# A change to a kernel

A Trainium2 kernel in raw Bass. Each change is traced through the code before it is run; then its result is given, and at the end why.

## The inputs

From the reference program:

~~~python
kernel_name = 'mk_cond_seq_d4_seqx_r4_77bd22'
~~~

The reference program's inputs, by name, type and shape:

~~~text
x: float32 [32, 256, 288]
cond_1152: float32 [32, 288]
L0_cond_w_mod: float32 [288, 1728]
L0_cond_b_mod: float32 [1728]
L0_cond_w_qkv: float32 [288, 864]
L0_cond_b_qkv: float32 [864]
L0_cond_g_q: float32 [18]
L0_cond_g_k: float32 [18]
L0_cond_w_proj: float32 [288, 288]
L0_cond_b_proj: float32 [288]
L0_cond_w1: float32 [288, 1152]
L0_cond_b1: float32 [1152]
L0_cond_w2: float32 [1152, 288]
L0_cond_b2: float32 [288]
L1_cond_qkv_w: float32 [288, 864]
L1_cond_qkv_b: float32 [864]
L1_cond_out_w: float32 [288, 288]
L1_cond_out_b: float32 [288]
L1_cond_w1: float32 [288, 1152]
L1_cond_b1: float32 [1152]
L1_cond_w2: float32 [1152, 288]
L1_cond_b2: float32 [288]
L1_cond_ada_w: float32 [288, 1728]
L1_cond_ada_b: float32 [1728]
L2_cond_w_qkv: float32 [288, 864]
L2_cond_b_qkv: float32 [864]
L2_cond_w_proj: float32 [288, 288]
L2_cond_b_proj: float32 [288]
L2_cond_qn_g: float32 [18]
L2_cond_qn_b: float32 [18]
L2_cond_kn_g: float32 [18]
L2_cond_kn_b: float32 [18]
L2_cond_w1: float32 [288, 1152]
L2_cond_b1: float32 [1152]
L2_cond_w2: float32 [1152, 288]
L2_cond_b2: float32 [288]
L2_cond_w_ada: float32 [288, 1728]
L2_cond_b_ada: float32 [1728]
L3_cond_P: float32 [288, 64]
L3_cond_W: float32 [2016, 288]
L3_cond_b: float32 [2016]
~~~

## The kernel

This version passes the check below. Parts that the changes do not touch are left out, as marked.

~~~python
from contextlib import ExitStack
import numpy as np
import concourse.bass as bass
from concourse import mybir
F32 = mybir.dt.float32
F32R = mybir.dt.float32r
I32 = mybir.dt.int32
ALU = mybir.AluOpType
ACT = mybir.ActivationFunctionType
AX = mybir.AxisListType
B, T, D = 32, 256, 288
H, HD = 16, 18
F = 4 * D
LAYERS = 3
P = 128
NT = T // P
KC, KP = 3, 96
FULL = 2
# ... lines 19 to 22 left out
PAIRS = H // 2
# ... lines 24 to 29 left out
PER_RUN = dict(
# ... lines 31 to 33 left out
    a_pr=2, a_prd=2, a_xa=16, a_x1=2, a_warm=2,
# ... lines 35 to 40 left out
def build(nc, t):
    with ExitStack() as ctx:
# ... lines 43 to 49 left out
        def wait(eng, name, run, k):
            value = upto(name, run, k)
            if not (isinstance(value, int) and value <= 0):
                eng.wait_ge(s[name], value)
        S = ps("S", [P, 4, 512])
        ABANK = [ps("A0", [P, 512]), ps("A1", [P, 512])]
        MBANK = [ps("M0", [P, 512]), ps("M1", [P, 512])]
# ... lines 57 to 66 left out
        wqkv = [sb(f"wqkv_{h}", [P, FULL, 3 * D], F32R) for h in ("hi", "lo")] + [sb("wqkv_mix", [P, 3 * D], F32R)]
        wo = [sb(f"wo_{h}", [P, FULL, D], F32R) for h in ("hi", "lo")] + [sb("wo_mix", [P, D], F32R)]
        w1 = [sb(f"w1_{h}", [P, FULL, F], F32R) for h in ("hi", "lo")] + [sb("w1_mix", [P, F], F32R)]
        w2 = [sb(f"w2_{h}", [P, FM, D], F32R) for h in ("hi", "lo")]
# ... lines 71 to 77 left out
        amod = sb("amod", [P, 6])
        oraw = sb("oraw", [P, 4, T])
        xf = sb("xf", [P, KC, T])
# ... lines 81 to 89 left out
        oh, ol = (sb(f"o_{h}", [P, FULL, T], F32R) for h in ("hi", "lo"))
# ... lines 91 to 138 left out
        w_lo = sem("w_lo")
        v_in = [sem("v_in0"), sem("v_in1")]
        v_hi = sem("v_hi")
        v_lo = sem("v_lo")
        p_in = sem("p_in")
# ... lines 144 to 160 left out
        NCH = 2 * KC
# ... lines 162 to 175 left out
        def high_a(act, layer):
            act.wait_ge(w_in, 16 * NCH * (layer + 1))
            for c, (_, to) in enumerate(a_chunks(layer)):
                if c < KC and QK_EPS[layer] is not None:
                    act.wait_ge(w_mean, (layer // 2) * KC + c + 1)
                act.activation(to[0], arrive[c], ACT.Identity).then_inc(w_hi, 1)
        def high_m(act, layer, cs):
            for c in cs:
                _, rows, cols, to = m_chunks(layer)[c]
                act.wait_ge(v_in[c % V_RING], 16 * (layer * NCH // V_RING + c // V_RING + 1))
                act.activation(to[0], vst[c % V_RING][0:rows, 0:cols], ACT.Identity).then_inc(v_hi, 1)
# ... lines 187 to 192 left out
        def low_m(pool, layer, cs):
# ... lines 194 to 212 left out
        def low_a(dve, layer):
            dve.wait_ge(w_in, 16 * NCH * (layer + 1))
# ... lines 215 to 218 left out
            for c, (_, to) in enumerate(a_chunks(layer)):
                dve.wait_ge(w_hi, layer * NCH + c + 1)
                if c % KC == FULL:
                    low_mix(dve, to[1], arrive[c]).then_inc(w_lo, 1)
                else:
                    dve.tensor_tensor(to[1], arrive[c], to[0].bitcast(F32), ALU.subtract).then_inc(w_lo, 1)
        def constant_wait(eng):
            eng.nop(nofuse=True)
        steps = [0]
        par = 0
        for layer in range(LAYERS):
# ... lines 230 to 236 stand in the diff
            w = t[layer]
            def qk_run(n):
                return n - B if layer == 2 else n
            def wait_normed(eng, n):
                if eps is None:
                    wait(eng, "a_qkvd", n, 4)
# ... lines 243 to 259 stand in the diff
            if rot:
                parameter_loads += [(bet[:, 0:HD], w["bq"].partition_broadcast(P)), (bet[:, HD:2 * HD], w["bk"].partition_broadcast(P))]
            par += len(parameter_loads)
            with ExitStack() as lc:
                block = lc.enter_context(nc.Block())
                @block.sync
                def _(sp):
                    def load_x(n):
                        wait(sp, "a_xn", n, 0)
                        sp.dma_start(xld[:, :, :], src[n - first].rearrange("(t p) d -> p t d", p=P)).then_inc(s["a_x"], 16)
                    def load_xa(n):
                        wait(sp, "a_x1", n, 0)
                        if isinstance(n, int) and n == first:
                            sp.wait_ge(w_lo, NCH * (layer + 1))
                        sp.dma_start(xa[:, :, :], src[n - first].rearrange("(t p) d -> p t d", p=P)).then_inc(s["a_xa"], 16)
                    def load_gA(n):
                        wait(sp, "a_x1", n, 0)
                        sp.dma_start(gA[:, :], gates[layer, n - first, 0:D].partition_broadcast(P)).then_inc(s["a_g"], 16)
# ... lines 278 to 283 stand in the diff
                    def store(n):
                        if rot:
                            wait(sp, "r_x3", n - first, 2)
# ... lines 287 to 307 stand in the diff
                        sp.dma_start(to, ap).then_inc(p_in, 16)
                    load_m(sp, layer, range(V_RING))
                    slots(sp, slot)
                    sp.wait_ge(s["m_out"], upto("m_out", last, 0))
                @block.gpsimd
                def _(pool):
# ... lines 314 to 328 left out
                    def A_mod(n, layer, first):
                        wait(pool, "a_xf", n, 0)
                        pool.tensor_copy(amod[:, :], modT[:, layer, 0:6, bass.ds(n - first, 1)].rearrange("p c b -> p (c b)")).then_inc(s["a_mod"], 1)
                    def M_mod(n):
                        wait(pool, "m_xf", n, 0)
                        pool.tensor_copy(mmod[:, :], modT[:, layer, 6:12, bass.ds(n - first, 1)].rearrange("p c b -> p (c b)")).then_inc(s["m_mod"], 1)
                    def A_rstd(n):
# ... lines 336 to 341 left out
                    def M_rstd(n):
# ... lines 343 to 352 left out
                    def A_xh(n):
# ... lines 354 to 360 left out
                    def M_xh(n):
                        wait(pool, "m_h", n, 0)
                        for c in range(KC):
# ... lines 364 to 366 left out
                            pool.tensor_scalar(to, of, 1.0, 0.0, ALU.mult, ALU.add).then_inc(s["m_xh"], 1)
                    def A_v(n):
                        wait(pool, "a_pv", n, 0)
                        wait(pool, "a_qkvd", n, 6)
                        constant_wait(pool)
                        for i in range(NT):
                            pool.tensor_copy(V[:, i, :, 1:1 + HD], vraw[:, i, :].rearrange("p (h d) -> p h d", h=H)).then_inc(s["a_v"], 1)
                    def M_residual(n):
                        wait(pool, "m_g", n, 16)
                        wait(pool, "m_x2", n, 0)
# ... lines 377 to 379 left out
                        pool.tensor_tensor(xb[:, :, :], x1[:, :, :], gbM[:, :].unsqueeze(1).broadcast_to([P, NT, D]), ALU.add).then_inc(s["m_xb"], 1)
                    def M_hh(n, f):
                        wait(pool, "m_y", n, 0)
                        wait(pool, "m_hf", n, f + 1)
                        m = min(2, FM - 2 * f)
# ... lines 385 to 410 stand in the diff
                @block.scalar
                def _(act):
                    if layer == 0:
                        high_a(act, layer)
                    act.wait_ge(p_in, 16 * par)
                    def M_xf(n):
                        wait(act, "m_mod", n, 1)
                        wait(act, "m_hl", n, 0)
                        if rot:
                            wait(act, "r_z", n - first, 0)
                        for c in range(KC):
                            if c != 1:
                                wait(act, "m_xT", n, c // 2 + 1)
# ... lines 424 to 429 stand in the diff
                            wait(act, "m_xl", n, 1)
                        if f >= 2:
                            wait(act, "m_hl", n, f - 1)
                        c = T * min(2, FM - 2 * f)
                        act.activation(hf[:, f % 2, 0:c], MBANK[f % 2][:, 0:c], ACT.Gelu if rot else ACT.Gelu_apprx_tanh).then_inc(s["m_hf"], 1)
                    def A_qkv(n, f):
                        if f == 0:
                            if eps is None:
# ... lines 438 to 443 left out
                        i, part = (f // 2, f % 2) if f < 4 else (f - 4, 2)
# ... lines 445 to 453 left out
                    def A_square(n):
                        wait(act, "a_qkvd", n, 4)
                        wait(act, "a_pv", n - 1, 0)
                        wait(act, "a_hs", qk_run(n), 0)
                        act.activation(sq, qk[:, :, :].rearrange("p t c -> p (t c)"), ACT.Square).then_inc(s["a_sq"], 1)
# ... lines 459 to 466 left out
                    def load_table(n, i, function):
                        wait(act, "a_warm", n, i)
                        act.activation(warm[:, i:i + 1], mhalf[:, 0:1], function).then_inc(s["a_warm"], 1)
                    def A_exp(n, p, g, h):
# ... lines 471 to 474 left out
                        wait(act, "a_S", n, PAIRS + g + 1)
                        act.activation(pT[:, g % 2, 2 * h:2 * h + 2, :], S[:, 2 * h:2 * h + 2, :], ACT.Exp, scale=float(HD) ** -0.5).then_inc(s["a_ex"], 1)
                    def A_ohi(n):
                        wait(act, "a_nT", n, 1)
                        act.activation(oh.rearrange("p m c -> p (m c)"), ABANK[0][:, :], ACT.Identity).then_inc(s["a_oh"], 1)
                        wait(act, "a_nT", n, 2)
                        act.activation(om[0:KP, :], ABANK[1][0:KP, 0:T], ACT.Identity).then_inc(s["a_oh"], 1)
                    def R_x(n):
                        b = n - first
                        wait(act, "r_T", b, 1)
                        act.activation(xf2[0:KP, 0:2, :].rearrange("p m c -> p (m c)"), MBANK[1][0:KP, :], ACT.Identity).then_inc(s["r_x"], 1)
                        wait(act, "r_T", b, 2)
                        act.activation(xf2[0:KP, 2, :], MBANK[0][0:KP, 0:T], ACT.Identity).then_inc(s["r_x"], 1)
                    def R_z(n):
                        wait(act, "r_z", n - first, 1)
                        act.activation(zT[:, :], MBANK[1][0:ROT, 0:T], ACT.Identity).then_inc(s["r_zs"], 1)
# ... lines 491 to 535 stand in the diff
                    STEPS_X = 1
                    STEPS_P = 0 if eps is None else 14 if rot else 13
                    STEPS_A = 1
                    STEPS_M = 2
                    base = steps[0]
                    state = {}
                    def own(op):
                        op.then_inc(dve_step, 1)
                        state["k"] += 1
                        dve.wait_ge(dve_step, state["from"] + state["k"])
                    def parameters():
                        dve.wait_ge(p_in, 16 * par)
# ... lines 548 to 550 left out
                    def A_stats(n):
# ... lines 552 to 569 left out
                    def A_norm(n):
                        wait(dve, "a_st", n, 1)
                        wait(dve, "a_xT", n, 0)
# ... lines 573 to 577 left out
                    def M_norm(n):
                        wait(dve, "m_st", n, 1)
                        wait(dve, "m_xT", n, 0)
                        wait(dve, "m_rs", n, 1)
                        for i in range(NT):
# ... lines 583 to 597 stand in the diff
                    def A_xl(n):
                        wait(dve, "a_qkv", n, 0)
                        wait(dve, "a_xh", n, 2)
                        low_x(xf, xh[:, :, :], xl[:, :, :], xm).then_inc(s["a_xl"], 1)
                    def M_xl(n):
                        wait(dve, "m_h", n, 0)
                        wait(dve, "m_xh", n, 3)
                        low_x(xf2, xh2[:, :, :], xl2[:, :, :], xm2).then_inc(s["m_xl"], 1)
                    heads = qk[:, :, :].rearrange("p t c -> p (t c)").rearrange("p (g d) -> p g d", d=HD)
                    def A_heads_sum(n):
                        wait(dve, "a_sq", qk_run(n), 1)
                        op = dve.tensor_reduce(nv[:, :], sq.rearrange("p (g d) -> p g d", d=HD), AX.X, ALU.add)
                        op.then_inc(s["a_hs"], 1)
                        wait(dve, "a_hs", qk_run(n), 1)
                    def A_heads_rstd(n):
# ... lines 613 to 619 left out
                    def A_heads_norm(n, m):
                        wait(dve, "a_T", n, 0)
                        by_head = qk.rearrange("p t (x h d) -> p t x h d", x=2, d=HD)
                        scale = ny[:, :].rearrange("p (t x h) -> p t x h", t=NT, x=2)
# ... lines 624 to 630 left out
                        if rot:
                            for j in range(NT):
                                part = qk[:, j, 0:2 * D].rearrange("p (x h d) -> p x h d", h=H, d=HD)
# ... lines 634 to 644 left out
                    def A_lo(n, f):
                        for x, (bank, done, hi) in enumerate(((S[:, 2 * f, :], "a_qlo", "a_qhi"), (S[:, 2 * f + 1, :], "a_klo", "a_khi"))):
                            wait(dve, hi, n, f + 1)
                            t = (qT, kT)[x]
                            dve.tensor_tensor(t[:, 1, 2 * f:2 * f + 2, :].rearrange("p m c -> p (m c)"), bank,
                                              t[:, 0, 2 * f:2 * f + 2, :].rearrange("p m c -> p (m c)").bitcast(F32), ALU.subtract).then_inc(s[done], 1)
                    def M_hl(n, f):
                        wait(dve, "m_hh", n, f + 1)
                        m = min(2, FM - 2 * f)
                        dve.tensor_tensor(hl[:, 2 * f:2 * f + m, :].rearrange("p m c -> p (m c)"), hf[:, f % 2, 0:m * T],
                                          hh[:, 2 * f:2 * f + m, :].rearrange("p m c -> p (m c)").bitcast(F32),
                                          ALU.subtract).then_inc(s["m_hl"], 1)
                    def A_max(n, p):
# ... lines 658 to 663 left out
                    def A_negmax(n):
                        wait(dve, "a_nmT", n, 0)
                        wait(dve, "a_mx", n, PAIRS)
                        dve.tensor_scalar(nm4[:, :, :, 0:H], mx[:, :, :, :].rearrange("p q a t -> p t (q a)").unsqueeze(2).broadcast_to([P, NT, 4, H]),
                                          -1.0, None, ALU.mult).then_inc(s["a_nm"], 1)
# ... lines 669 to 692 left out
                    def A_x1(n):
# ... lines 694 to 698 left out
                        for i in range(NT):
                            wait(dve, "a_pr", n, i + 1)
                            dve.tensor_tensor(x1[:, i, :], ABANK[i][:, 0:D], gA[:, :], ALU.mult).then_inc(s["a_prd"], 1)
                            wait(dve, "a_prd", n, i + 1)
                            dve.tensor_tensor(x1[:, i, :], x1[:, i, :], xa[:, i, :], ALU.add).then_inc(s["a_x1"], 1)
# ... lines 704 to 706 left out
                    def M_x2(n, i):
# ... lines 708 to 711 left out
                        own(dve.tensor_tensor(xo[:, i, :], MBANK[1 - i][:, 0:D], gM[:, :], ALU.mult))
                        dve.tensor_tensor(xo[:, i, :], xo[:, i, :], xb[:, i, :], ALU.add).then_inc(s["m_x2"], 1)
                    def R_x3(n):
                        wait(dve, "m_x2", n, 2)
                        wait(dve, "r_T", n - first, 2)
# ... lines 717 to 727 stand in the diff
                        state["k"] = 0
                        if p is not None and a is None and layer == 0:
# ... lines 730 to 802 stand in the diff
                def _(pe):
                    def products(x, w):
                        hi, lo, mix = x
                        w_hi, w_lo, w_mix = w
                        return ([(hi[:, k, :], w_hi[:, k, :]) for k in range(FULL)] + [(hi[:, k, :], w_lo[:, k, :]) for k in range(FULL)]
                                + [(lo[:, k, :], w_hi[:, k, :]) for k in range(FULL)] + [(mix[0:MIX, :], w_mix[0:MIX, :])])
# ... lines 809 to 813 left out
                    def turn_chunk(x, bank, i, c):
                        of = x[:, i, c * P:min((c + 1) * P, WIDE)]
                        return pe.transpose(bank[0:KP if c == FULL else P, (c % 2) * T + i * P:(c % 2) * T + (i + 1) * P], of, ident[:, :])
                    def turn3(x, banks, done, run):
                        for c in range(KC):
                            for i in range(NT):
# ... lines 820 to 831 stand in the diff
                            for i in range(NT):
                                op = turn_chunk(xn, MBANK[1], i, c)
                        op.then_inc(s["a_xT"], 1)
                    def A_qkv(n, f):
                        if f == 0:
                            wait(pe, "a_xl", n, 1)
# ... lines 838 to 841 left out
                        i, part = (f // 2, f % 2) if f < 4 else (f - 4, 2)
                        tokens(ABANK[f % 2][:, 0:D], (xh, xl, xm), wqkv, i, slice(part * D, (part + 1) * D)).then_inc(s["a_qkv"], 1)
# ... lines 844 to 849 left out
                    def A_turn_qk(n):
# ... lines 851 to 855 left out
                    def A_scores(n, p):
# ... lines 857 to 868 left out
                    def A_turn_max(n, p):
# ... lines 870 to 876 left out
                    def A_scoresT(n, g):
# ... lines 878 to 892 left out
                    def A_pv(n, g):
# ... lines 894 to 902 left out
                    def A_turn_o(n):
# ... lines 904 to 909 left out
                    def A_turn_n(n):
                        wait(pe, "a_on", n, 4)
                        turn3(on, ABANK, "a_nT", n)
                    def A_proj(n):
# ... lines 914 to 921 stand in the diff
                        wait(pe, "m_xn", n, 2)
                        turn3(xn2, MBANK, "m_xT", n)
                    def M_up_part(n, m, terms):
                        f, i = divmod(m, 2)
                        every = products((xh2, xl2, xm2), w1)
                        for j in terms:
                            of, by = every[j]
                            if m == 0 and j < FULL:
                                wait(pe, "m_xh", n, j + 1)
                            if m == 0 and j == 2 * FULL:
# ... lines 932 to 937 left out
                    def M_up_first(n):
# ... lines 939 to 946 left out
                    def M_up(n, f):
                        wait(pe, "m_hf", n, f - 1)
                        for m in range(2 * f, min(2 * f + 2, FM)):
                            M_up_part(n, m, HIGH + LOW)
                    DOWN = [(j, k) for ks_ in (range(6), range(6, FM)) for j in range(2) for k in ks_] + [(2, k) for k in range(FM)]
                    def M_down(n, i, lo, hi):
# ... lines 953 to 967 left out
                    def R_turn(n, p=None):
# ... lines 969 to 977 left out
                    def R_z(n):
                        wait(pe, "r_x", n - first, 2)
                        for k in range(KC):
                            op = pe.matmul(MBANK[1][0:ROT, 0:T], U[:, k, :], xf2[0:KP, k, :], start=(k == 0), stop=(k == KC - 1))
                        op.then_inc(s["r_z"], 1)
                    def R_y(n):
                        wait(pe, "r_zs", n - first, 1)
                        wait(pe, "r_e", n - first, 16)
                        constant_wait(pe)
                        pe.matmul(MBANK[0][0:ROT, 0:T], eb[:, :], zT[:, :], start=True, stop=True).then_inc(s["r_y"], 1)
                    def R_out(n):
# ... lines 989 to 1078 stand in the diff
    with ExitStack() as ctx:
        def sb(name, shape, dt=F32):
            return ctx.enter_context(nc.sbuf_tensor(name, shape, dt))
        cT = sb("cT", [KP, KC, B])
        sT = sb("sT", [KP, KC, B])
        wmod = sb("wmod", [KP, 2, KC, 6 * D])
        bmodT = sb("bmodT", [P, LAYERS, 12])
        bgate = sb("bgate", [B, LAYERS, 2 * D])
        grow = sb("grow", [B, 2 * D])
        WJ = 16
        wr = sb("wr", [KP, KC, 2, WJ, ROT])
# ... lines 1090 to 1100 left out
        after = sb("after", [P, ROT])
# ... lines 1102 to 1234 left out
        def _(dve):
# ... lines 1236 to 1282 left out
            for c in range(NJ):
# ... lines 1284 to 1292 left out
                part = Bm[:, :, c * WJ:(c + 1) * WJ]
# ... lines 1294 to 1405 left out
def kernel(**inputs):
# ... lines 1407 to 1419 left out
    for i, names in enumerate(_LAYER):
        p = f"L{i}_cond_"
        t[i] = {}
        for k, name in names.items():
# ... lines 1424 to 1431 left out
            else:
                t[i][k] = give(f"L{i}_{k}", a)
                if k in ("wqkv", "wo", "w1"):
                    bias = np.asarray(inputs[p + names["b" + k[1:]]]).reshape(1, -1)
# ... lines 1436 to 1449 left out
~~~

## The check

Each version is built for the chip and then run in the instruction-level simulator with its race detector on. The run must end, and the outputs must be finite and agree with the reference within bounds. A version can fail by a data race, a semaphore race, a deadlock, NaN or inf, wrong values, a read of memory that it has not written, or a refusal by the build. The simulator fills memory that was never written with NaN and refuses most reads of bytes that still belong to an earlier tile.

## Change 1, to the kernel above

~~~diff
--- before.py
+++ after.py
@@ -230,7 +230,7 @@
             first, last = layer * B, layer * B + B
             src = t["x"] if layer == 0 else mid[layer - 1]
             dst = t["out"] if layer == LAYERS - 1 else mid[layer]
-            start = first + 2
+            start = first + 3
             rot = layer == LAYERS - 1
             eps = QK_EPS[layer]
             early = (0,) if eps is None else (0, 1)
@@ -243,17 +243,17 @@
                 else:
                     wait(eng, "a_nrm", qk_run(n), 1)
             def slots(eng, slot):
-                slot(None, None, None, first)
-                slot(None, None, first, first + 1)
-                slot(first, None, first + 1, first + 2)
-                slot(first + 1, first, first + 2, first + 3)
+                slot(None, None, None, None, first)
+                slot(None, None, None, first, first + 1)
+                slot(first, None, None, first + 1, first + 2)
+                slot(first + 1, first, None, first + 2, first + 3)
+                slot(first + 2, first + 1, first, first + 3, first + 4)
                 with eng.Fori(start, last - 2) as n:
-                    slot(n, n - 1, n + 1, n + 2)
-                slot(last - 2, last - 3, last - 1, None)
-                slot(last - 1, last - 2, None, None)
-                slot(None, last - 1, None, None)
-            def opened(a):
-                return min(a + 2, last) if isinstance(a, int) else a + 2
+                    slot(n, n - 1, n - 2, n + 1, n + 2)
+                slot(last - 2, last - 3, last - 4, last - 1, None)
+                slot(last - 1, last - 2, last - 3, None, None)
+                slot(None, last - 1, last - 2, None, None)
+                slot(None, None, last - 1, None, None)
             parameter_loads = [(b2[:, :], w["b2"].partition_broadcast(P))]
             if eps is not None:
                 parameter_loads += [(gam[:, 0:HD], w["gq"].partition_broadcast(P)), (gam[:, HD:2 * HD], w["gk"].partition_broadcast(P))]
@@ -278,6 +278,7 @@
                     def load_gM(n):
                         wait(sp, "m_x2", n, 0)
                         sp.dma_start(gM[:, :], gates[layer, n - first, D:2 * D].partition_broadcast(P)).then_inc(s["m_g"], 16)
+                    def load_e(n):
                         if rot:
                             wait(sp, "r_y", n - first, 0)
                             sp.dma_start(eb[:, :], expm[n - first]).then_inc(s["r_e"], 16)
@@ -287,21 +288,23 @@
                         else:
                             wait(sp, "m_x2", n, 2)
                         sp.dma_start(dst[n - first].rearrange("(t p) d -> p t d", p=P), xo[:, :, :]).then_inc(s["m_out"], 16)
-                    def slot(a, m, p, nxt):
+                    def slot(a, m, d, p, nxt):
                         if a is None and m is not None and layer < LAYERS - 1:
                             wait(sp, "a_x1", last, 0)
                             load_a(sp, layer + 1)
+                        if nxt is not None:
+                            load_x(nxt)
                         if a is not None:
                             load_gA(a)
                             load_xa(a)
-                        if nxt is not None:
-                            load_x(nxt)
                         if m is not None:
                             load_gM(m)
+                        if rot and d is not None:
+                            load_e(d)
                         if a is not None and m is None:
                             load_m(sp, layer, range(V_RING, NCH))
-                        if m is not None:
-                            store(m)
+                        if d is not None:
+                            store(d)
                     if layer == 0:
                         load_a(sp, layer)
                     for to, ap in parameter_loads:
@@ -385,26 +388,31 @@
                         constant_wait(pool)
                         pool.tensor_scalar(hh[:, 2 * f:2 * f + m, :].rearrange("p m c -> p (m c)"), hf[:, f % 2, 0:m * T],
                                            1.0, 0.0, ALU.mult, ALU.add).then_inc(s["m_hh"], 1)
-                    def slot(a, m, p, nxt):
+                    def slot(a, m, d, p, nxt):
                         if nxt is not None and p is None and layer == 0:
                             constants()
-                        if m is not None:
-                            M_mod(m)
-                            M_rstd(m)
                         if a is not None and m is None:
                             pool.wait_ge(p_in, 16 * par)
                             low_m(pool, layer, range(NCH))
                         if m is not None:
+                            M_mod(m)
+                        if nxt is not None:
+                            A_mod(nxt, layer, first)
+                        if m is not None:
+                            M_rstd(m)
+                        if nxt is not None:
+                            A_rstd(nxt)
+                            A_xh(nxt)
+                        if m is not None and not rot:
                             M_xh(m)
+                        if p is not None:
+                            A_v(p)
+                        if m is not None:
                             M_residual(m)
+                            if rot:
+                                M_xh(m)
                             for f in range(5):
                                 M_hh(m, f)
-                        if nxt is not None:
-                            A_mod(nxt, layer, first)
-                            A_rstd(nxt)
-                            A_xh(nxt)
-                        if p is not None:
-                            A_v(p)
                     if layer == 0:
                         one_rows()
                     slots(pool, slot)
@@ -424,6 +432,15 @@
                             r = KP if c == FULL else P
                             act.activation(xf2[0:r, c, :], MBANK[c // 2][0:r, (c % 2) * T:(c % 2 + 1) * T], ACT.Identity,
                                            bias=mmod[0:r, c:c + 1], scale=mmod[0:r, 3 + c:4 + c]).then_inc(s["m_xf"], 1)
+                    def A_xf(n, c):
+                        if c == 0:
+                            wait(act, "a_mod", n, 1)
+                            wait(act, "a_xl", n, 0)
+                        if c != 1:
+                            wait(act, "a_xT", n, c // 2 + 1)
+                        r = KP if c == FULL else P
+                        act.activation(xf[0:r, c, :], MBANK[1][0:r, (c % 2) * T:(c % 2 + 1) * T], ACT.Identity,
+                                       bias=amod[0:r, c:c + 1], scale=amod[0:r, 3 + c:4 + c]).then_inc(s["a_xf"], 1)
                     def M_gelu(n, f):
                         wait(act, "m_h", n, f + 1)
                         if f == 0:
@@ -491,45 +508,70 @@
                     def R_y(n):
                         wait(act, "r_y", n - first, 1)
                         act.activation(yT[:, :], MBANK[0][0:ROT, 0:T], ACT.Identity).then_inc(s["r_ys"], 1)
-                    def slot(a, m, p, nxt):
-                        if a is None and p is not None:
-                            act.wait_ge(w_lo, NCH * (layer + 1))
-                        if a is not None and m is None:
-                            high_m(act, layer, range(KC))
-                        if p is not None:
-                            for f in range(4):
-                                A_qkv(p, f)
-                            if eps is not None:
-                                A_square(p)
-                        if m is not None:
-                            M_xf(m)
-                        if p is not None:
-                            A_qkv(p, 4)
-                            A_qkv(p, 5)
-                        if a is not None and m is None:
-                            high_m(act, layer, range(KC, NCH))
-                        if a is None and m is not None and layer < LAYERS - 1:
-                            wait(act, "a_pr", last, 0)
-                            high_a(act, layer + 1)
-                        if m is not None:
-                            for f in range(5):
-                                M_gelu(m, f)
+                    def slot(a, m, d, p, nxt):
+                        if a is None and p is None and nxt is not None:
+                            A_xf(nxt, 0)
+                            A_xf(nxt, 1)
+                            A_xf(nxt, 2)
                         if a is not None:
-                            load_table(a, 0, ACT.Exp)
+                            if m is None:
+                                high_m(act, layer, range(KC))
                             A_shift(a)
                             for i in range(2 * QUADS):
                                 A_exp(a, p, i // 2, i % 2)
+                                if nxt is not None and i == 3:
+                                    A_xf(nxt, 0)
+                                    A_xf(nxt, 1)
+                                if nxt is not None and i == 5:
+                                    A_xf(nxt, 2)
+                        elif p is not None:
+                            A_xf(nxt, 0)
+                            A_xf(nxt, 1)
+                            A_xf(nxt, 2)
+                        if rot and d is not None:
+                            R_x(d)
+                            R_z(d)
+                            R_y(d)
+                        if m is not None and not rot:
+                            M_xf(m)
+                        if a is not None:
                             load_table(a, 1, ACT.Gelu if rot else ACT.Gelu_apprx_tanh)
                         if p is not None:
                             A_hi(p, 0)
                             A_hi(p, 1)
-                        if rot and m is not None:
-                            R_x(m)
-                        if a is not None:
+                        if a is not None and m is None:
+                            high_m(act, layer, range(KC, NCH))
+                        if m is not None and rot:
+                            M_xf(m)
+                        if a is not None and rot:
                             A_ohi(a)
-                        if rot and m is not None:
-                            R_z(m)
-                            R_y(m)
+                        if m is not None:
+                            M_gelu(m, 0)
+                            M_gelu(m, 1)
+                        if a is not None and not rot:
+                            A_ohi(a)
+                        if m is not None:
+                            M_gelu(m, 2)
+                            M_gelu(m, 3)
+                        if nxt is not None:
+                            if p is None:
+                                act.wait_ge(w_lo, NCH * (layer + 1))
+                            A_qkv(nxt, 0)
+                        if m is not None:
+                            M_gelu(m, 4)
+                        if p is not None:
+                            load_table(p, 0, ACT.Exp)
+                        if nxt is not None:
+                            A_qkv(nxt, 1)
+                            A_qkv(nxt, 2)
+                            A_qkv(nxt, 3)
+                            if eps is not None:
+                                A_square(nxt)
+                            A_qkv(nxt, 4)
+                            A_qkv(nxt, 5)
+                        if a is None and m is not None and layer < LAYERS - 1:
+                            wait(act, "a_pr", last, 0)
+                            high_a(act, layer + 1)
                     slots(act, slot)
                 @block.vector
                 def _(dve):
@@ -583,15 +625,6 @@
                             dve.tensor_scalar(xn2[:, i, 0:D], x1[:, i, :], mvM[:, i, 0:1], rsM[:, i:i + 1], ALU.subtract, ALU.mult)
                             dve.tensor_scalar(xn2[:, i, D:WIDE].rearrange("p (r c) -> p r c", r=2), again(x1[:, i, :]),
                                               mvM[:, i, 0:1], rsM[:, i:i + 1], ALU.subtract, ALU.mult).then_inc(s["m_xn"], 1)
-                    def A_xf(n, c):
-                        if c == 0:
-                            wait(dve, "a_mod", n, 1)
-                            wait(dve, "a_xl", n, 0)
-                        if c != 1:
-                            wait(dve, "a_xT", n, c // 2 + 1)
-                        r = KP if c == FULL else P
-                        dve.tensor_scalar(xf[0:r, c, :], MBANK[1][0:r, (c % 2) * T:(c % 2 + 1) * T], amod[0:r, 3 + c:4 + c],
-                                          amod[0:r, c:c + 1], ALU.mult, ALU.add).then_inc(s["a_xf"], 1)
                     def low_x(full, hi, lo, mix):
                         dve.tensor_tensor(lo, full[:, 0:FULL, :], hi.bitcast(F32), ALU.subtract)
                         return dve.tensor_tensor(mix[REST:2 * REST, :], full[REST:2 * REST, FULL, :], mix[REST:2 * REST, :].bitcast(F32), ALU.subtract)
@@ -717,11 +750,11 @@
                         for i in range(NT):
                             wait(dve, "r_o", n - first, i + 1)
                             dve.tensor_tensor(xo[:, i, :], MBANK[1 - i][:, 0:D], xo[:, i, :], ALU.add).then_inc(s["r_x3"], 1)
-                    def slot(a, m, p, nxt):
+                    def slot(a, m, d, p, nxt):
                         if a is not None:
-                            done = opened(a) - first, (min(a + 1, last) if isinstance(a, int) else a + 1) - first, a - first, (a - 1 - first if m is not None else 0)
-                        elif m is not None:
-                            done = B, B, B, B - 1
+                            done = [(min(a + k, last) if isinstance(a, int) else a + k) - first for k in (2, 1, 0)] + [a - 2 - first if d is not None else 0]
+                        elif m is not None or d is not None:
+                            done = B, B, B, (B - 2 if m is not None else B - 1)
                         else:
                             done = (0 if p is None else 1), 0, 0, 0
                         state["from"] = base + done[0] * STEPS_X + done[1] * STEPS_P + done[2] * STEPS_A + done[3] * STEPS_M
@@ -730,73 +763,82 @@
                             dve.wait_ge(set_done, 14)
                         if a is not None and m is None:
                             low_m_mix(dve, layer)
+                        if d is not None:
+                            M_x2(d, 0)
                         if m is not None:
                             M_stats(m)
-                        if a is not None:
-                            A_max(a, 0)
-                            A_max(a, 1)
-                        if m is not None:
-                            if isinstance(m, int) and m == first:
-                                dve.wait_ge(v_lo, NCH * (layer + 1))
-                            M_norm(m)
-                        if a is not None:
-                            for i in range(2, 6):
-                                A_max(a, i)
-                        if m is not None:
-                            M_xl(m)
-                        if a is not None:
-                            A_max(a, 6)
-                            A_max(a, 7)
-                            A_negmax(a)
-                        if a is None and m is not None and layer < LAYERS - 1:
-                            wait(dve, "a_pr", last, 0)
-                            low_a(dve, layer + 1)
+                        if nxt is not None:
+                            A_stats(nxt)
                         if p is not None and eps is not None:
                             A_heads_sum(p)
-                        if m is not None:
-                            M_hl(m, 0)
-                        if p is not None and eps is not None:
-                            A_heads_rstd(p)
-                        if p is not None and eps is not None:
-                            A_heads_norm(p, m)
-                        if m is not None:
-                            for f in range(1 if p is None or eps is None else 3 if rot else 2, 5):
-                                M_hl(m, f)
                         if nxt is not None:
-                            A_stats(nxt)
                             A_norm(nxt)
                             if a is None and p is None:
                                 parameters()
                                 if layer == 0:
                                     low_a(dve, layer)
                         if m is not None:
-                            M_x2(m, 0)
+                            if isinstance(m, int) and m == first:
+                                dve.wait_ge(v_lo, NCH * (layer + 1))
+                            M_norm(m)
+                        if p is not None and eps is not None:
+                            A_heads_rstd(p)
+                        if d is not None:
+                            M_x2(d, 1)
+                        if p is not None and eps is not None:
+                            A_heads_norm(p, None)
                         if nxt is not None:
-                            A_xf(nxt, 0)
-                            A_xf(nxt, 1)
-                            A_xf(nxt, 2)
+                            A_xl(nxt)
                         if a is not None:
                             A_oraw(a, 0)
                             A_oraw(a, 1)
-                        if nxt is not None:
-                            A_xl(nxt)
-                        if m is not None and rot:
-                            M_x2(m, 1)
+                        if m is not None and not rot:
+                            M_xl(m)
                         if p is not None:
                             A_lo(p, 0)
+                            A_lo(p, 1)
+                        if d is not None and rot:
+                            R_x3(d)
                         if a is not None:
                             A_out(a)
                         if p is not None:
-                            A_lo(p, 1)
+                            A_max(p, 0)
+                        if m is not None and rot:
+                            M_xl(m)
+                        if p is not None:
+                            A_max(p, 1)
+                        if m is not None and not rot:
+                            M_hl(m, 0)
                         if a is not None:
                             A_olo(a)
-                        if m is not None and not rot:
-                            M_x2(m, 1)
+                        if m is not None:
+                            if rot:
+                                M_hl(m, 0)
+                            M_hl(m, 1)
+                        if p is not None:
+                            A_max(p, 2)
                         if a is not None:
                             A_x1(a)
-                        if m is not None and rot:
-                            R_x3(m)
-                        assert state["k"] == STEPS_X * (nxt is not None) + STEPS_P * (p is not None) + STEPS_A * (a is not None) + STEPS_M * (m is not None)
+                        if p is not None:
+                            A_max(p, 3)
+                        if m is not None:
+                            M_hl(m, 2)
+                        if p is not None:
+                            A_max(p, 4)
+                        if m is not None:
+                            M_hl(m, 3)
+                        if p is not None:
+                            A_max(p, 5)
+                            A_max(p, 6)
+                        if m is not None:
+                            M_hl(m, 4)
+                        if p is not None:
+                            A_max(p, 7)
+                            A_negmax(p)
+                        if a is None and m is not None and layer < LAYERS - 1:
+                            wait(dve, "a_pr", last, 0)
+                            low_a(dve, layer + 1)
+                        assert state["k"] == STEPS_X * (nxt is not None) + STEPS_P * (p is not None) + STEPS_A * (a is not None) + STEPS_M * (d is not None)
                     slots(dve, slot)
                     steps[0] = base + B * (STEPS_X + STEPS_P + STEPS_A + STEPS_M)
                 @block.tensor
@@ -820,12 +862,12 @@
                                 op = turn_chunk(x, banks[c // 2], i, c)
                             if c:
                                 op.then_inc(s[done], 1)
-                    def A_turn(n, m, part):
+                    def A_turn(n, d, part):
                         if part == 0:
                             wait(pe, "a_xn", n, 2)
                             wait(pe, "a_xf", n, 0)
-                            if m is not None:
-                                wait(pe, "m_x2", m, 1)
+                            if d is not None:
+                                wait(pe, "m_x2", d, 1)
                         else:
                             wait(pe, "a_xf", n, 2)
                         for c in ((0, 1), (2,))[part]:
@@ -914,8 +956,9 @@
                         wait(pe, "a_ol", n, 2)
                         for i in range(NT):
                             tokens(ABANK[i][:, 0:D], (oh, ol, om), wo, i, slice(0, D)).then_inc(s["a_pr"], 1)
-                    def M_turn(n, a):
-                        wait(pe, "a_xf", last if a is None else opened(a), 0)
+                    def M_turn(n, nxt):
+                        if nxt is not None:
+                            wait(pe, "a_xf", nxt, 3)
                         if rot:
                             wait(pe, "r_x3", n - first, 0)
                         wait(pe, "m_x2", n, 0)
@@ -989,90 +1032,101 @@
                         wait(pe, "r_ys", n - first, 1)
                         for i in range(NT):
                             pe.matmul(MBANK[1 - i][:, 0:D], yT[:, i * P:(i + 1) * P], UT[:, :], start=True, stop=True).then_inc(s["r_o"], 1)
-                    def slot(a, m, p, nxt):
-                        def down(i, lo, hi):
-                            if m is not None and hi > lo:
-                                M_down(m, i, lo, hi)
-                        if a is None and p is None and nxt is not None:
-                            A_turn(nxt, m, 0)
-                            A_turn(nxt, m, 1)
-                            return
-                        if a is None and p is not None:
-                            pe.wait_ge(w_lo, NCH * (layer + 1))
-                            for f in range(6):
-                                A_qkv(p, f)
-                            A_turn(nxt, m, 0)
-                            A_turn(nxt, m, 1)
-                            if layer == 0:
+                    def slot(a, m, d, p, nxt):
+                        def down0(lo, hi):
+                            if m is not None:
+                                M_down(m, 0, lo, hi)
+                        def down1(lo, hi):
+                            if d is not None:
+                                M_down(d, 1, lo, hi)
+                        def score(i):
+                            if p is not None:
+                                A_scores(p, i)
+                        def qkv(f):
+                            if nxt is not None:
+                                A_qkv(nxt, f)
+                        def up(f):
+                            if m is not None:
+                                M_up(m, f)
+                        def first_up():
+                            if m is not None:
+                                if isinstance(m, int) and m == first:
+                                    pe.wait_ge(v_lo, NCH * (layer + 1))
+                                M_up_first(m)
+                        if a is None:
+                            down1(0, 27)
+                        if a is not None:
+                            A_turn_max(a, p)
+                            A_scoresT(a, 0)
+                            down1(0, 14 if rot else 9)
+                            A_scoresT(a, 1)
+                            A_pv(a, 0)
+                            if rot:
+                                down1(14, 27)
+                        if nxt is not None:
+                            A_turn(nxt, d, 0)
+                        if a is not None:
+                            if not rot:
+                                down1(9, 18)
+                            A_scoresT(a, 2)
+                            A_pv(a, 1)
+                        if nxt is not None:
+                            A_turn(nxt, d, 1)
+                        if a is not None:
+                            if not rot:
+                                down1(18, 27)
+                            A_scoresT(a, 3)
+                        if rot and d is not None:
+                            R_turn(d, nxt)
+                        if a is not None:
+                            A_pv(a, 2)
+                        if rot and d is not None:
+                            R_z(d)
+                        if m is not None and not rot:
+                            M_turn(m, nxt)
+                        if a is not None:
+                            A_pv(a, 3)
+                        if rot and d is not None:
+                            R_y(d)
+                        if p is not None:
+                            if a is None and layer == 0:
                                 pe.wait_ge(set_done, 14)
                             A_turn_qk(p)
-                            return
-                        if a is None:
-                            M_turn(m, a)
-                            M_up_first(m)
-                            for f in range(2, 5):
-                                M_up(m, f)
-                            down(0, 0, 27)
-                            down(1, 0, 27)
-                            if rot:
-                                R_turn(m)
-                                R_z(m)
-                                R_y(m)
-                                R_out(m)
-                            return
-                        for i in range(PAIRS):
-                            A_scores(a, i)
-                            if p is not None and 1 <= i < 7:
-                                A_qkv(p, i - 1)
-                            if i == 3 and m is not None:
-                                M_turn(m, a)
-                                if isinstance(m, int) and m == first:
-                                    pe.wait_ge(v_lo, NCH * (layer + 1))
-                        if m is not None:
-                            M_up_first(m)
-                            M_up(m, 2)
-                            M_up(m, 3)
-                        A_turn_max(a, p)
-                        if m is not None:
-                            M_up(m, 4)
-                        A_scoresT(a, 0)
-                        down(0, 0, 9)
-                        A_scoresT(a, 1)
-                        A_pv(a, 0)
-                        down(0, 9, 18)
-                        A_scoresT(a, 2)
-                        A_pv(a, 1)
-                        down(0, 18, 27)
-                        A_scoresT(a, 3)
-                        here = 12 if rot else 6
-                        down(1, 0, here)
-                        if nxt is not None:
-                            A_turn(nxt, m, 0)
-                        A_pv(a, 2)
-                        down(1, here, 2 * here)
-                        if nxt is not None:
-                            A_turn(nxt, m, 1)
-                        A_pv(a, 3)
-                        if p is not None:
-                            A_turn_qk(p)
+                        if rot and d is not None:
+                            R_out(d)
+                        if a is not None:
+                            A_turn_o(a)
+                        if m is not None and rot:
+                            M_turn(m, nxt)
+                        if not rot:
+                            first_up()
+                        score(0)
+                        score(1)
+                        if a is not None:
+                            A_turn_n(a)
                         if rot:
-                            down(1, 24, 27)
-                        else:
-                            down(1, 12, 17)
-                        A_turn_o(a)
-                        if rot and m is not None:
-                            R_turn(m, nxt)
-                        if not rot:
-                            down(1, 17, 22)
-                        A_turn_n(a)
-                        if not rot:
-                            down(1, 22, 27)
-                        if rot and m is not None:
-                            R_z(m)
-                        A_proj(a)
-                        if rot and m is not None:
-                            R_y(m)
-                            R_out(m)
+                            first_up()
+                        up(2)
+                        score(2)
+                        if a is not None:
+                            A_proj(a)
+                        score(3)
+                        up(3)
+                        score(4)
+                        if nxt is not None and p is None:
+                            pe.wait_ge(w_lo, NCH * (layer + 1))
+                        qkv(0)
+                        score(5)
+                        up(4)
+                        qkv(1)
+                        score(6)
+                        qkv(2)
+                        score(7)
+                        qkv(3)
+                        down0(0, 14)
+                        qkv(4)
+                        down0(14, 27)
+                        qkv(5)
                     slots(pe, slot)
 def preamble(nc, t, sem, S, ABANK, MBANK, ident, modT, U, UT, mhalf, low_rows, gates, expm):
     HB = B // 2
~~~

### Trace

1. The hunks in order.
 - `start = first + 3`; `slots` gets a fifth role `d`; `opened` goes.
 - Sync: `load_e` is split off, `load_x` goes first, and `store` and `load_e` take `d`.
 - Pool: `low_m` goes to the head of the slot, and `A_mod`, `A_rstd`, `A_xh`, `A_v` are re-ordered around the `m` work.
 - Scalar: a new `A_xf` reads `MBANK[1]` and `amod`, writes `xf` and increments `a_xf`. The slot is rewritten and `high_m` splits around `A_shift`, `A_exp`, `A_xf`.
 - Vector: its `A_xf` is removed, `done` is recomputed, and the slot is rewritten with `M_x2(d, ·)`.
 - Tensor: `A_turn(n, d, part)`, `M_turn(n, nxt)`, slot rewritten; `M_down(·, 1)` belongs to `d`, `M_down(·, 0)` to `m`.

2. Does the list of slots give each run every role once? With B = 32 and first = 0, `nxt` takes 0 to 4 in the five opening slots, then 5 to 31 in `Fori(3, 30)`. Role `a` takes 0, 1, 2, then 3 to 29, then 30 and 31. Role `d` takes 0 in the fifth slot, 1 to 27 in the loop, then 28, 29, 30, 31. Role `m` takes 0 and 1 before the loop, 2 to 28 in it, and 29, 30, 31 after. Each run is covered once, in the order nxt, p, a, m, d.

3. Does `state["from"]` agree with the `own` steps? At a = 0 the earlier counts are nxt 2, p 1, a 0, d 0, and the formula gives 2, 1, 0, 0. At a = 2, d = 0, it gives 4, 3, 2, 0. At a = 30 the `min` gives 32, 31, 30, 28. With m = 31, d = 30 it gives B, B, B, 30; with d = 31 alone it gives 31. The assertion charges `STEPS_M` to `d`, where `M_x2` now stands. The counts close.

4. Is the new `A_xf` legal and equal? It is `act.activation(xf[0:r, c, :], MBANK[1]..., ACT.Identity, bias=amod[0:r, c:c + 1], scale=amod[0:r, 3 + c:4 + c])`. The removed form multiplied by column 3 + c and added column c. The Trainium skill on ScalarE states func(scale·in + bias) with per-partition operands, and that engine can read PSUM. The waits `a_mod` n,1, `a_xl` n,0 and `a_xT` moved along with it. The operands close; its place in the queue remains for step 7.

5. Does `MBANK[1]` hold two results at once? `down0` writes the product of `m` there at the end of a slot. In the next slot `M_x2(d, 0)` reads it, and `A_turn` has `wait(pe, "m_x2", d, 1)` before its transposes. `M_turn` has `wait(pe, "a_xf", nxt, 3)`, so all three reads of the transposed x are complete before `turn3(xn2, MBANK, ...)` writes. This sharing is ordered.

6. Are the `a_warm` increments still in run order? The slot p = 0 runs `load_table(0, 0, ...)`. The slot a = 0 runs `load_table(0, 1, ...)` and then `load_table(1, 0, ...)`. The waits are for 0, 1 and 2 earlier increments, in that order. At a = 31, p is None, so only index 1 is issued. This closes.

7. The slot that converts the M weights is `slot(first, None, None, first + 1, first + 2)`, so a = 0, m None, p = 1, nxt = 2. On Scalar the order is: `high_m(act, layer, range(KC))`, chunks 0 to 2; `A_shift(0)`; `A_exp` for i = 0 to 3; then at i == 3 `A_xf(2, 0)`, opening with `wait(act, "a_mod", n, 1)`. Only after the remaining `A_exp`, `load_table` and `A_hi` comes `high_m(act, layer, range(KC, NCH))`, chunks 3 to 5. The waits sit in one engine's stream, so chunks 3 to 5 cannot start before `a_mod` counts run 2.

8. Who increments `a_mod` for run 2? Only Pool's `A_mod(n, layer, first)`. In this slot Pool runs `pool.wait_ge(p_in, 16 * par)`, then `low_m(pool, layer, range(NCH))` over all six chunks, and then `A_mod(nxt, layer, first)`. The earlier Pool slots issued `A_mod` for runs 0 and 1 only, so no earlier increment can stand in.

9. Can `low_m` end without chunks 3 to 5 of `high_m`? Its body is left out. What prints: `low_a` waits `w_hi` per chunk and subtracts the rounded high part, and `high_m` increments `v_hi` once per chunk after writing `to[0]`. A low half is the arriving chunk minus that high half, so Pool needs the high half first. The staging ring points the same way: `vst[c % V_RING]` with V_RING buffers, and the `v_in` expression returns to a buffer for a later chunk. A ring of fewer than six buffers makes later chunks depend on earlier ones being consumed by `high_m`. Whether the hidden lines contain exactly a `v_hi` wait cannot be read off, but the data require one.

10. Does the passing order avoid the same loop? There Scalar ran `high_m` 0 to 2, `A_qkv(p, 0..3)`, and `high_m` 3 to 5. The `A_qkv` work needed only run p's products, prepared by Pool one slot earlier. `A_xf(nxt, ·)` was on Vector, so Scalar never needed this slot's `A_mod` ahead of chunks 3 to 5. The change moved a consumer of `a_mod` in front of them and left the producer behind `low_m`.

11. Could the loop be broken from elsewhere? Sync's `load_m(sp, layer, range(V_RING, NCH))` supplies staging only and writes no `v_hi`. Vector's `low_m_mix` handles the mix chunks and increments neither `v_hi` nor `a_mod` in printed lines. Tensor's `A_turn(2, d, ...)` does not release Scalar from `a_mod`. The ring is: Scalar at `A_xf(2, 0)` needs Pool's `A_mod(2)`; Pool is inside `low_m` and needs `v_hi` from Scalar's chunks 3 to 5.

12. Do the two earlier slots run up to there? In the first, Pool does `A_mod(0)` and Scalar does `A_xf(0, 0..2)`, then `A_qkv(0, ·)` after `w_lo`. In the second, Pool does `A_mod(1)`, `A_xh(1)`, `A_v(0)`, and Scalar runs `A_xf(1, ·)`, `A_hi(0, ·)`, `A_qkv(1, ·)`. Neither contains `low_m`, and `w_lo` comes from Vector's `low_a` on its own path. No stop shows there.

13. Weighing: banks, counters and roles close in the printed lines. The one cycle lies in layer 0's third slot, does not depend on timing, and precedes any output. The forecast is a hang: Scalar waits for ever on `a_mod`, and Pool on the high halves of M chunks 3 to 5. The remaining doubt is the unprinted body of `low_m`.

Verdict before the run: it deadlocks (chance of passing: 7 in 100).

### Result

The version deadlocked.

~~~text
DeadlockException: Deadlock detected!
simulate(): machine quiescent with 18 timeline(s) still parked — deadlock:
  core 0 I-2941: parked on SemWait { wait: SyncWait { sync_type: semaphore, id: 199, ant_name: Some("v_lo"), wait_mode: sem_ge_imm, wait_value: Some(4), wait_reg: None }, receive_overhead_ns: 0 }
  core 0 I-3116: parked on SemWait { wait: SyncWait { sync_type: semaphore, id: 198, ant_name: Some("v_hi"), wait_mode: sem_ge_imm, wait_value: Some(4), wait_reg: None }, receive_overhead_ns: 35 }
  core 0 I-3619: parked on SemWait { wait: SyncWait { sync_type: semaphore, id: 159, ant_name: Some("a_mod"), wait_mode: sem_ge_imm, wait_value: Some(3), wait_reg: None }, receive_overhead_ns: 4 }
  core 0 I-4307: parked on SemWait { wait: SyncWait { sync_type: semaphore, id: 104, ant_name: Some("a_rs"), wait_mode: sem_ge_imm, wait_value: Some(3), wait_reg: None }, receive_overhead_ns: 7 }
[cut]
~~~

## Trying a fix

Steps 7 to 11 found it: Scalar parks on `a_mod` 3, Pool on `v_hi` 4. `a_rs` 3 is likely Vector's `A_norm(2)`, so `A_rstd(2)` must also precede chunk 3's low half. Splitting Pool's `low_m` at `KC` does that, leaving chunks 0 to 2 first.

~~~diff
--- before.py
+++ after.py
@@ -394,5 +394,5 @@
                         if a is not None and m is None:
                             pool.wait_ge(p_in, 16 * par)
-                            low_m(pool, layer, range(NCH))
+                            low_m(pool, layer, range(KC))
                         if m is not None:
                             M_mod(m)
@@ -408,4 +408,6 @@
                         if p is not None:
                             A_v(p)
+                        if a is not None and m is None:
+                            low_m(pool, layer, range(KC, NCH))
                         if m is not None:
                             M_residual(m)
~~~

Pool now runs `A_mod(2)`, `A_rstd(2)`, `A_xh(2)` and `A_v(1)` before waiting for chunk 3, so Scalar can pass `A_xf` and `A_hi` to reach it. Vector's `low_m_mix` stays ahead of chunk 3 through `A_norm(2)`, which should keep the `v_lo` counts ordered. The remaining risk is the unprinted body of `low_m`, which takes a list of chunks, and faults in later slots that the stop concealed, such as a bank or counter race. Chance of passing: 72 in 100.

The patched version passed the check.

The run confirms the cause. The patch cures the ring: `A_mod(2)` and `A_rstd(2)` no longer stand behind the low halves of chunks 3 to 5. The two hunks were tested only together. Given up, for its second half, is the place of `low_m` at the slot's head, which it had in that slot of the first kernel too. The forecast's ordering of `v_lo` rests partly on left-out lines. The patched version was not run on a chip.

## Why change 1 failed

The rule comes from the code: a wait must not stand, in its engine's stream, ahead of the increment that the producer it waits for needs first.

In the first kernel the whole `low_m` before `A_mod` was safe because `A_xf` ran on Vector, and nothing before chunks 3 to 5 of `high_m` on Scalar needed this slot's `A_mod`.

A chip would hang too: the Trainium skill on debugging hangs names unsatisfiable semaphore waits as a cause. Not run there.

The trace in hindsight. The forecast was right. Steps 7 to 9 decided it: Scalar's order, the sole producer of `a_mod`, and Pool's need of chunks 3 to 5.

One clause of step 10 is false: Tensor makes run p's products in the same slot, and what Pool and Vector prepared one slot earlier are their operands `xh` and `xl`. Step 10 is also incomplete: between the two `high_m` calls the old Scalar order also had `A_square(p)` where `eps` is set, `A_qkv(p, 4)` and `A_qkv(p, 5)`. Its conclusion stands.

Step 9 inferred the wait inside `low_m`, whose body is left out. The parked `v_hi` wait, with a patched version that only splits the `low_m` call and moves its second half, bears that out, and with it answers the doubt in step 13. Step 13 counts one cycle and leaves out a second path through the same `low_m`: `A_xf(2, 0)` also waits on `a_xT`, which needs `A_turn(2, ...)` and, before it, most likely Vector's `A_norm(2)`, the parked `a_rs` wait. No fault of another kind showed.

To carry over. When an operation moves to another engine's queue, or within its own, list the waits it brings and check, for each producer, whether that producer sits, directly or through further waits, behind work needing a later instruction of that queue, above all in the opening slots with one-time weight conversion.
